# A change to a kernel

A Trainium2 kernel in raw Bass. Each change is traced through the code before it is run; then its result is given, and at the end why.

## The inputs

From the reference program:

~~~python
kernel_name = 'mk_adaln_d1_jaxref_r4_04c994'
~~~

The reference program's inputs, by name, type and shape:

~~~text
L0_attn_hidden_states: float32 [4, 512, 512]
L0_attn_Wq: float32 [512, 384]
L0_attn_Wk: float32 [512, 384]
L0_attn_Wv: float32 [512, 768]
L0_attn_Wa: float32 [512, 6]
L0_attn_Wb: float32 [512, 6]
L0_attn_Wg: float32 [512, 768]
L0_attn_Wo: float32 [768, 512]
L0_attn_conv_wq: float32 [384, 4]
L0_attn_conv_wk: float32 [384, 4]
L0_attn_conv_wv: float32 [768, 4]
L0_attn_A_log: float32 [6]
L0_attn_dt_bias: float32 [6]
L0_attn_norm_weight: float32 [128]
L0_ffn_w_gate: float32 [2048, 512]
L0_ffn_w_up: float32 [2048, 512]
L0_ffn_w_down: float32 [512, 2048]
L0_c: float32 [4, 512]
L0_wmod: float32 [512, 3072]
~~~

## The kernel

This version passes the check below. Parts that the changes do not touch are left out, as marked.

~~~python
import itertools
import numpy as np
import concourse.bass as bass
from concourse import mybir
NB, SEQ, D, H, DK, DV, FF = 4, 512, 512, 6, 64, 128, 2048
NS = SEQ // 128
HEADS = [0, 2, 4, 1, 3, 5]
EPS = 1e-5
NT1 = 19
CONSTS = ["ident", "SG", "LE", "CH0", "CH1"]
def constants():
    i = np.arange(128)
# ... lines 13 to 27 left out
        for half in range(2):
# ... lines 29 to 39 left out
    pick = np.zeros((128, 3, 32), np.float32)
# ... lines 41 to 45 left out
def build(nc, x, W1, cw, dtb, alog, nw, Wo, cT, wmod, wg, cst, out):
# ... lines 47 to 49 left out
    def at(off, shape, dt=f32):
        names[0] += 1
        n = 4
        for s in shape[1:]:
            n *= s
        assert off % 32 == 0 and off + n <= 229216, (off, n)
        return nc.alloc_sbuf_tensor_at(f"t{names[0]}", shape, dt, offset=off)
# ... lines 57 to 59 left out
        def new(self, shape, dt=f32):
            n = 4
            for s in shape[1:]:
                n *= s
            t = at(self.p, shape, dt)
            self.p += (n + 31) // 32 * 32
            return t
    scrU = nc.dram_tensor("scrU", (16, 128, 15, 128), f32).ap()
# ... lines 68 to 71 left out
    M = Map(16384)
    NC_ = len(CONSTS) * 128
    NX = NC_ + 512 + 256 + 192
    cs = M.new([128, NX + 104])
    C = {n: cs[:, i * 128:(i + 1) * 128] for i, n in enumerate(CONSTS)}
# ... lines 77 to 79 left out
    epsc, onec, halves = cs[:, NX:NX + 1], cs[:, NX + 1:NX + 2], cs[:, NX + 2:NX + 4]
    fold = cs[:, NX + 4:NX + 8]
    pick = cs[:, NX + 8:NX + 104].rearrange("p (m c) -> p m c", m=3)
    ident = C["ident"]
# ... lines 84 to 88 left out
    g, beta, br, rk, EGR, glo = (M.new([128, 16, H]) for _ in range(6))
# ... lines 90 to 99 left out
    Hhi, Hlo = A_.new([128, NB, 4, SEQ], f32r), A_.new([128, NB, 4, SEQ], f32r)
# ... lines 101 to 104 left out
    Y = [A_.new([128, SEQ]) for _ in range(2)]
    O = [A_.new([128, SEQ]) for _ in range(3)]
    Am = A_.new([128, NS, 24, 32])
    EI = [A_.new([128, H, 64]) for _ in range(4)]
    Ab = [A_.new([128, H, 64]) for _ in range(2)]
    GMT = [A_.new([128, H, 32]) for _ in range(2)]
    P_at = [top - (4 - i) * 12288 for i in range(4)]
    nAp, Pp = at(P_at[1], [128, 3, 32, 32]), at(P_at[2], [128, 3, 32, 32])
# ... lines 113 to 118 stand in the diff
    S_ = Map(p_off)
    X = [S_.new([128, D]) for _ in range(4)] + O[2:3]
    XN = [S_.new([128, D]) for _ in range(2)] + O[0:2]
    wm, modn = [S_.new([128, 4, 512])], S_.new([128, 2, D])
    wm.append(S_.new([128, 4, 512]))
    sgn, cTt = S_.new([4, D]), S_.new([128, 4, 32])
    S_.p = P_at[3]
    HF = [S_.new([128, SEQ]) for _ in range(4)]
# ... lines 127 to 129 left out
    Wearly = [at(e_off + i * 2048, [128, 4, 128], f32r) for i in range(4)]
    WH, WL = Whi + Wearly[0:2], Wlo + Wearly[2:4]
    ab = at(am_off, [12, NB * SEQ])
    zt = at(am_off + 8192, [128, 16, 12])
    z2, z3, z4, z5, kq2 = (at(am_off + 8960 + i * 384, [128, 16, H]) for i in range(5))
    B_ = Map(top)
    S = B_.new([128, NB * 3, 128])
    Sg = B_.new([128, H, 128])
    GMh, GMl = B_.new([128, H, 64], f32r), B_.new([128, H, 64], f32r)
    U = [B_.new([128, 9, 128]) for _ in range(2)]
    Eb = B_.new([128, H, 64])
    assert B_.p <= top + 32768
    B_.p = top + 32768
    PAT = [B_.new([128, H, 128]) for _ in range(2)]
    EXb, EXq = B_.new([128, 3, 2, 64]), B_.new([128, 3, 2, 64])
    QgT = [B_.new([128, 3, 128]) for _ in range(2)]
    KgT = B_.new([128, 3, 128])
    Kd = [B_.new([128, 3, 2, 64]) for _ in range(2)]
    Xs, dl = B_.new([128, H, 128]), B_.new([128, H, 128])
# ... lines 149 to 156 stand in the diff
    wol_off = B_.p
    Wot = B_.new([128, H, D])
    Wol = at(wol_off, [128, H, D], f32r)
    gaB = B_.new([128, 2, D])
    XN1 = [B_.new([128, D]) for _ in range(2)]
    YB = [B_.new([128, D]) for _ in range(2)]
    assert B_.p <= 229216, B_.p
    yb_off = B_.p - 8192
    c0 = Map(p_off - 3 * NB * SEQ * 4)
# ... lines 166 to 200 left out
    PSt = nc.alloc_psum_tensor("ps", [128, 8, 512], f32)
    def bank(i):
        return PSt[:, i, :]
# ... lines 204 to 210 left out
    def sem(name):
        if name not in sems:
            sems[name] = nc.alloc_semaphore(name)
        return sems[name]
    def at_least(tok):
        return sem(tok[0]), tok[1]
    plan, count = [], {}
    def step(kind, **f):
        f["kind"] = kind
        plan.append(f)
        return f
    def tick(name, by=1):
        count[name] = count.get(name, 0) + by
        return name, count[name]
# ... lines 225 to 262 left out
    def take():
        p = pairs["n"] % 2 if last_pair is None else last_pair
        pairs["n"] += 1
        return p, pairs["free"][p]
    def pfree(p, tok):
        pairs["free"][p] = tok
    def k2_sum(half):
        p, free = take()
# ... lines 271 to 354 left out
        p, free = take()
        step("k2_turn", bank=4 + 2 * p, free=free)
        pfree(p, ("v_k2", 4))
    def late_mods():
        for r in (2, 3, 4, 5):
            p, free = take()
            step("mod_row", r=r, bank=4 + 2 * p, free=free)
            if r < 4:
                step("load_mod", r=r + 2)
            pfree(p, ("v_mod", r + 1))
            yield
            p, free = take()
            if r % 2:
                step("mod_gate", r=r, n=r // 2 - 1, bank=4 + 2 * p, free=free)
                pfree(p, ("v_gn", 5 * (r // 2 - 1) + 3))
            else:
                step("mod_turn", r=r, n=1 + r // 2, dst=1 + r // 2, bank=4 + 2 * p, free=free)
                pfree(p, tick("v_turn"))
            yield
# ... lines 374 to 377 left out
    def inverse_1(s):
# ... lines 379 to 387 left out
        for w in range(4):
            u = 4 * s + w
            if w % 2 == 0:
                p, free = take()
            step("inv_exp", u=u, bank=4 + 2 * p + w % 2, free=free)
            if w % 2:
                pfree(p, ("a_iexp", u + 1))
# ... lines 395 to 397 left out
        yield
        for w in range(4):
            u = 4 * s + w
            p, free = take()
            step("inv_kk", u=u, p=p, free=free)
# ... lines 403 to 429 stand in the diff
    def merge(s):
        for w in range(5):
            if w < 4:
                p, free = take()
                step("merge_a", u=4 * s + w, p=p, free=free)
                pfree(p, tick("a_mg", 2))
            if w:
                p, free = take()
                step("merge_b", u=4 * s + w - 1, p=p, free=free)
                pfree(p, tick("v_mg", 2))
            yield
    lanes = [[(0, 1, k_stage()), (4, 2, inverse_1(0)), (4, 2, inverse_1(1)), (4, 2, inverse_1(2)),
# ... lines 442 to 449 stand in the diff
            return False
        return len(lane[0]) < 5 or made[lane[0][3]] >= lane[0][4]
    def begin(now):
        for l, lane in enumerate(lanes):
            if running[l] is None and due(lane, now):
                running[l] = lane.pop(0)
            left[l] = running[l][1] if running[l] else 0
    def side(l, n=99):
        while running[l] and left[l] and n:
            left[l] -= 1
            n -= 1
            if next(running[l][2], "end") == "end":
                running[l] = None
                if due(lanes[l], slot):
                    running[l] = lanes[l].pop(0)
# ... lines 465 to 468 left out
    stored = {}
# ... lines 470 to 472 left out
        stored[(tile, b)] = o_free[o]
# ... lines 474 to 482 left out
        p, free = take()
        step(kind, u=u, p=p, free=free)
# ... lines 485 to 501 left out
    for n, tile in enumerate(tile_seq):
        for b in range(4):
# ... lines 504 to 519 left out
            if tile >= 9:
# ... lines 521 to 524 left out
                a = tick("a_gate")
                release(i, a)
                tail_of(o, a, tile, b)
            else:
                y = ys["n"] % 2
                step("conv_in", j=3 + tile, bank=i, done=t, y=y, n=ys["n"], tap=tap)
                tick("a_conv")
                put_out()
                for k in range(3):
                    step("conv_tap", j=3 + tile, bank=i, y=y, tap=tap, d=k)
                left[1] = min(left[1], 2)
                tap += 1
                release(i, tick("v_tap", 3))
                ys["n"] += 1
# ... lines 539 to 550 stand in the diff
    gate_free = [bank_free[i] for i in range(4)]
    step("load_u", u=1, used=proj_of[3])
    step("load_wo")
    step("load_g", u=0)
    step("load_g", u=1)
    step("load_xb", u=0)
    step("load_xb", u=1)
    def setup_b(u):
        if u == 0:
            for b in range(2):
                p, free = take()
                step("gate_pair", b=b, bank=4 + 2 * p, free=free)
                pfree(p, tick("a_grow"))
                yield
            yield
# ... lines 566 to 728 left out
    def kcols(u):
        p, c = place(u)
        return kT[:, :, p, c, :]
# ... lines 732 to 774 left out
    def sync(e):
# ... lines 776 to 789 left out
        for st in plan:
            kind = st["kind"]
            if kind == "setup":
                load_x(0)
                e.dma_start(cTt[:, :, :], cT).then_inc(sem("d_cT"), 16)
# ... lines 795 to 816 left out
            elif kind == "store_u":
                o, b = st["o"], st["b"]
                e.wait_ge(*at_least(st["act"]))
                e.dma_start(scrU.rearrange("(s b) p j t -> b j p s t", b=4)[b, st["tile"]],
# ... lines 821 to 829 left out
            elif kind == "inv2_load":
                e.wait_ge(sem("d_a0"), 512)
                e.wait_ge(sem("d_a1"), 512)
                e.wait_ge(sem("v_gn"), 10)
                e.wait_ge(sem("v_turn"), 4)
# ... lines 835 to 840 stand in the diff
                for i in range(3):
                    e.dma_start(blocks[128 * i:128 * i + 128], Pp[:, i, :, :]).then_inc(sem("d_pp"), 16)
# ... lines 843 to 849 stand in the diff
                                scrP[s, k * 24:k * 24 + 24].rearrange("h c t -> c h t")).then_inc(sem(f"d_pin{s}"), 16)
            elif kind == "load_u":
                u = st["u"]
                p, c = place(u)
                if u < 2:
                    e.wait_ge(*at_least(st["used"]))
                    e.wait_ge(sem("v_mg"), final["v_mg"])
                else:
                    e.wait_ge(sem("rec_x"), u - 1)
                    e.wait_ge(sem("pr_kq"), u - 1)
# ... lines 860 to 862 left out
                for half in range(2):
                    e.dma_start(U[u % 2][:, :, 64 * half:64 * half + 64],
                                scrU[u // 4 * 4 + 2 * p + half, :, 0:9,
                                     c % 2 * 64:c % 2 * 64 + 64]).then_inc(sem(f"d_u{u % 2}"), 16)
# ... lines 867 to 905 left out
            elif kind == "load_xf":
                n = st["n"]
                b, s = CT[n]
                if n == 0:
                    e.wait_ge(sem("pr_kq"), 16)
# ... lines 911 to 934 left out
    def tensor(e):
        def mm(o, l, r_, start, stop):
            return e.matmul(o, l, r_, start=start, stop=stop, skip_group_check=True)
# ... lines 938 to 941 left out
        def tr(o, i, idn):
            return e.transpose(o, i, idn)
        for st in plan:
# ... lines 945 to 964 left out
            elif kind == "mod_gate":
# ... lines 966 to 968 left out
                mm(bank(st["bank"])[0:4, :], fold, modn[:, r % 2, :], True, True).then_inc(sem("mod_fold"), 1)
            elif kind == "turn_x":
# ... lines 971 to 978 left out
                t.then_inc(sem("tr"), 1)
# ... lines 980 to 989 left out
            elif kind == "gates":
                e.wait_ge(sem("v_ab"), 4)
                e.wait_ge(*at_least(st["free"]))
                for u in range(16):
                    p, c = place(u)
                    t = tr(bank(4 + 2 * st["p"])[:, u * 12:u * 12 + 12],
                           ab[:, (8 * p + c) * 128:(8 * p + c) * 128 + 128], ident[0:12, 0:12])
                t.then_inc(sem("gt"), 1)
            elif kind == "k2":
# ... lines 999 to 1001 left out
                for m in range(3):
                    for g_ in (2 * half, 2 * half + 1):
                        t = mm(bank(st["bank"])[32 * g_:32 * g_ + 32, :], pick[:, m, :], K2[g_ % 3][:, m, :],
                               m == 0, m == 2)
                t.then_inc(sem("k2"), 1)
            elif kind == "k2_turn":
                e.wait_ge(*at_least(st["free"]))
                e.wait_ge(sem("a_k2c"), 2)
# ... lines 1010 to 1015 stand in the diff
                e.wait_ge(*at_least(st["free"]))
                e.wait_ge(sem("d_cst"), 16)
                e.wait_ge(sem("v_g"), 1)
                for n, w_ in enumerate(("LE", "SG", "CH0", "CH1")):
                    t = mm(bk[:, n * 96:n * 96 + 96], C[w_], rhs, n == 0, True)
                t.then_inc(sem("sums"), 1)
            elif kind == "inv_exp":
# ... lines 1023 to 1028 left out
                mm(o, IDr[:, :], bc(lbh[:, u, :], 2, [128, H, 64]), True, False)
                mm(o, IDr[:, :], bc(lbl[:, u, :], 2, [128, H, 64]), False, False)
                mm(o, C["LE"], IG[u % 8][:, :, :], False, True).then_inc(sem("inv_g"), 1)
# ... lines 1032 to 1064 left out
            elif kind == "gate_pair":
# ... lines 1066 to 1069 left out
                mm(bank(st["bank"]), selp[:, b * 128:(b + 1) * 128], gnat[:, 0, :], True, True).then_inc(sem("grow"), 1)
            elif kind == "gate_row":
# ... lines 1072 to 1075 left out
                mm(bank(st["bank"]), sel[:, b * 128:(b + 1) * 128], gnat[:, 1, :], True, True).then_inc(sem("grow"), 1)
# ... lines 1077 to 1086 left out
            elif kind == "pr_exp":
# ... lines 1088 to 1091 left out
                mm(o, IDr[:, :], bc(ABr[:, :], 1, [128, H, 64]), True, False)
                mm(o, SGr[:, :], GMh[:, :, :], False, False)
                mm(o, SGr[:, :], GMl[:, :, :], False, True).then_inc(sem("pr_g"), 1)
                for m in range(3):
                    t = tr(bank(5 + 2 * p)[:, m * 128:m * 128 + 128], EXq[:, m, :, :].rearrange("p a t -> p (a t)"), ident)
                t.then_inc(sem("pr_q"), 1)
            elif kind == "pr_kq":
                u, p = st["u"], st["p"]
                e.wait_ge(*at_least(st["free"]))
                e.wait_ge(sem(f"d_u{u % 2}"), 32 * (u // 2 + 1))
                for m in range(3):
# ... lines 1103 to 1113 stand in the diff
                if u:
                    e.wait_ge(sem("a_dl"), u)
                else:
                    for tok in gate_free:
                        e.wait_ge(*at_least(tok))
                    e.wait_ge(sem("v_mg"), final["v_mg"])
                for m in range(3):
                    for par in range(2):
                        e.matmul(PSt[:, par, m * 128:m * 128 + 128], U[u % 2][:, 3 + par * 3 + m, :], ident,
# ... lines 1123 to 1230 left out
    def scalar(e):
        def act(o, i, f, **kw):
            return e.activation(o, i, f, **kw)
        def stat(u, n, name):
            act(rs[:, u:u + 1], mv[:, u, 1:2], ACT.Ln, bias=epsc).then_inc(sem(name), 1)
            e.wait_ge(sem(name), 2 * n + 1)
            act(rs[:, u:u + 1], rs[:, u:u + 1], ACT.Exp, scale=-0.5).then_inc(sem(name), 1)
        def modulate(n, i_sh, i_sc, u, bk, dst, name):
            for k in range(4):
                t = act(dst[:, k, :], bank(bk)[:, k * 128:(k + 1) * 128], ACT.Identity,
                        scale=modT[:, i_sc, k, u % 4:u % 4 + 1], bias=modT[:, i_sh, k, u % 4:u % 4 + 1])
# ... lines 1242 to 1244 left out
        for st in plan:
            kind = st["kind"]
            if kind == "setup":
                e.wait_ge(sem("d_cT"), 16)
# ... lines 1249 to 1259 left out
            elif kind == "mod":
                b, k = st["b"], st["k"]
                i = 4 * b + k
                e.wait_ge(sem("tr"), 4 * b + 4)
# ... lines 1264 to 1270 left out
                act(Hhi[:, b, k, :], HF[k][:, :], ACT.Copy).then_inc(sem("a_hi"), 1)
            elif kind == "split_w":
# ... lines 1273 to 1276 left out
                act(WH[h][:, :, :], Wraw[j % 2][:, :, :], ACT.Copy).then_inc(sem("a_whi"), 1)
            elif kind in ("conv_y", "conv_in"):
# ... lines 1279 to 1283 left out
                if kind == "conv_y":
# ... lines 1285 to 1288 left out
                    act(Y[tap_ % 2][:, 1:SEQ], bank(st["bank"])[:, 0:SEQ - 1], ACT.Copy,
                        scale=cwt[:, j, 2:3]).then_inc(sem("a_conv"), 1)
                else:
# ... lines 1292 to 1295 left out
                    act(Y[st["y"]][:, :], bank(st["bank"]), ACT.Copy, scale=cwt[:, j, 3:4]).then_inc(sem("a_conv"), 1)
# ... lines 1297 to 1306 left out
            elif kind == "gates":
# ... lines 1308 to 1312 left out
                act(z2[:, :, :], z2[:, :, :], ACT.Exp, scale=-1.0).then_inc(sem("a_z"), 1)
                act(z4[:, :, :], zt[:, :, 6:12], ACT.Exp, scale=-1.0).then_inc(sem("a_z"), 1)
# ... lines 1315 to 1323 left out
            elif kind == "k2_square":
                g_ = st["g"]
                e.wait_ge(sem("a_ksi"), 2 * (g_ // 2) + 2)
                if g_ < 2:
                    e.wait_ge(sem("p_lo"), 16)
                if g_ == 3:
                    e.wait_ge(sem("k2"), 1)
                half = 4 * (g_ % 2)
                act(K2[g_ % 3][:, :, :].rearrange("p m (c t) -> p m c t", c=4), kT[:, :, g_ // 2, half:half + 4, :],
                    ACT.Square).then_inc(sem("a_k2sq"), 1)
            elif kind == "k2":
                half = st["half"]
# ... lines 1336 to 1341 stand in the diff
                e.wait_ge(sem("a_k2"), 1)
                act(rk[:, :, :], z2[:, :, :], ACT.Exp, scale=-0.5).then_inc(sem("a_k2"), 1)
            elif kind == "inv_exp":
                u = st["u"]
                if u >= 4:
# ... lines 1347 to 1349 left out
                e.wait_ge(sem("inv_g"), u + 1)
# ... lines 1351 to 1356 left out
            elif kind == "inv_kk":
# ... lines 1358 to 1362 left out
                for c in range(2):
                    q = slice(64 * c + 32, 64 * c + 64)
                    act(Am[q, s, w * 6:w * 6 + 6, :], Ab[u % 2][q, :, 0:32], ACT.Copy).then_inc(sem("a_am"), 1)
            elif kind == "merge_a":
                u, p = st["u"], st["p"]
                e.wait_ge(sem("merge_a"), u + 1)
                for c in range(2):
                    q = slice(64 * c, 64 * c + 32)
                    act(evict(u)[q, :, :], PSt[q, 4 + 2 * p + c, 0:192].rearrange("p (h t) -> p h t", h=6),
                        ACT.Copy).then_inc(sem("a_mg"), 1)
            elif kind == "gate_pair":
# ... lines 1374 to 1376 left out
                act(gaB[:, b, :], bank(st["bank"]), ACT.Copy).then_inc(sem("a_grow"), 1)
            elif kind == "gate_row":
# ... lines 1379 to 1382 left out
                act(gbB[:, b, :], bank(st["bank"]), ACT.Copy).then_inc(sem("a_grow"), 1)
            elif kind == "split_wo":
# ... lines 1385 to 1391 left out
                act(w_, w_, ACT.Copy, scale=nwt[:, 0:1]).then_inc(sem("a_wo"), 1)
                e.wait_ge(sem("a_wo"), 2 * n + 1)
                act(wh_, w_, ACT.Copy).then_inc(sem("a_wo"), 1)
            elif kind == "pr_exb":
# ... lines 1396 to 1402 left out
                for dst, src in ((EXb, EGR[:, u, :]), (EXq, EX[:, 0, u, :])):
                    act(dst[:, :, :, :], bc(src.rearrange("p (a m) -> p m a", a=2), 3, [128, 3, 2, 64]),
                        ACT.Copy).then_inc(sem("a_exb"), 1)
# ... lines 1406 to 1412 left out
            elif kind == "rec_d":
# ... lines 1414 to 1417 left out
                act(heads(dl[:, :, :]), pair(0), ACT.Copy).then_inc(sem("a_dl"), 1)
# ... lines 1419 to 1424 left out
            elif kind == "po_ln":
                u = st["u"]
                e.wait_ge(sem("v_ms"), u + 1)
                if u:
                    e.wait_ge(sem("v_os"), u)
                act(rso[:, :], ssq[:, u % 2, :], ACT.Ln, scale=1.0 / 128).then_inc(sem("a_pn"), 1)
                e.wait_ge(sem("a_pn"), 2 * u + 1)
                act(rso[:, :], rso[:, :], ACT.Exp, scale=-0.5).then_inc(sem("a_pn"), 1)
            elif kind == "po_tr":
# ... lines 1434 to 1437 left out
                act(OZh[:, :, :], OZ[:, :, :], ACT.Copy).then_inc(sem("a_ozh"), 1)
# ... lines 1439 to 1442 left out
            elif kind == "split_ff":
# ... lines 1444 to 1451 left out
                act(Ghi[j % 4][:, :, :], Graw[:, :, :], ACT.Copy).then_inc(sem("a_ghi"), 1)
# ... lines 1453 to 1462 left out
            elif kind == "c_split":
# ... lines 1464 to 1467 left out
                elif n == 8:
                    e.wait_ge(sem("v_oz"), 16)
                    e.wait_ge(sem("v_ms"), 16)
# ... lines 1471 to 1473 left out
                act(norm_out(n)[0], HF2[n % 2][:, :, :], ACT.Copy).then_inc(sem("a_chi"), 1)
# ... lines 1475 to 1481 left out
                act(SI[n % 2][:, :], bank(st["bank"]), ACT.Silu).then_inc(sem("a_si"), 1)
            elif kind == "gu_up":
# ... lines 1484 to 1489 left out
                act(FH[st["f"]][:, :], GF[:, :], ACT.Copy).then_inc(sem("a_fh"), 1)
    def vector(e):
        def tt(o, a, b, op):
            return e.tensor_tensor(o, a, b, op)
# ... lines 1494 to 1497 left out
        def stats(u, slot_, src, n, name):
            if n >= 2:
                e.wait_ge(sem(name + "aggr"), n - 1)
            e.bn_stats(st6[:, slot_, :], src).then_inc(sem(name + "bn"), 1)
# ... lines 1502 to 1504 left out
        for st in plan:
# ... lines 1506 to 1509 left out
            elif kind == "norm":
                n = st["n"]
                if 2 <= n:
# ... lines 1513 to 1515 left out
                    if i >= 4:
                        e.wait_ge(sem("tr"), i - 3)
                    ts(XN[i % 4][:, :], X[i % 5][:, :], mv[:, u, 0:1], rs[:, u:u + 1], ALU.subtract,
                       ALU.mult).then_inc(sem("v_xn"), 1)
# ... lines 1520 to 1530 left out
                e.tensor_copy(modn[:, r % 2, :], bank(st["bank"])).then_inc(sem("v_mod"), 1)
            elif kind == "mod_turn":
                e.wait_ge(sem("turn"), st["n"] + 1)
                dst = modT[:, st["dst"], :, :].rearrange("p k b -> p (k b)")
                if st["dst"] % 2:
                    ts(dst, bank(st["bank"])[:, 0:16], 1.0, None, ALU.add, None).then_inc(sem("v_turn"), 1)
                else:
                    e.tensor_copy(dst, bank(st["bank"])[:, 0:16]).then_inc(sem("v_turn"), 1)
            elif kind == "mod_gate":
                r, n = st["r"], st["n"]
                src = bank(st["bank"])[0:4, :]
# ... lines 1542 to 1545 left out
                ts(sgn[:, :], src, 0.0, 2.0, ALU.is_ge, ALU.mult).then_inc(sem("v_gn"), 1)
                e.wait_ge(sem("v_gn"), k + 1)
                ts(sgn[:, :], sgn[:, :], -1.0, None, ALU.add, None).then_inc(sem("v_gn"), 1)
                e.wait_ge(sem("v_gn"), k + 2)
                tt(gnat[:, n, :], src, sgn[:, :], ALU.mult).then_inc(sem("v_gn"), 1)
# ... lines 1551 to 1553 left out
                tt(gnat[:, n, :], gnat[:, n, :], sgn[:, :], ALU.mult).then_inc(sem("v_gn"), 1)
# ... lines 1555 to 1564 left out
            elif kind == "conv":
# ... lines 1566 to 1568 left out
                for d in (1, 2):
                    e.scalar_tensor_tensor(yy[:, d + 1:SEQ], p_[:, 0:SEQ - d - 1], cwt[:, j, 2 - d:3 - d],
                                           yy[:, d + 1:SEQ], ALU.mult, ALU.add).then_inc(sem("v_tap"), 1)
                    e.wait_ge(sem("v_tap"), 3 * tap_ + d)
                e.scalar_tensor_tensor(kT[:, j, b // 2, :, 64 * (b % 2):64 * (b % 2) + 64], chunks(p_),
                                       cwt[:, j, 3:4], chunks(yy[:, :]), ALU.mult, ALU.add).then_inc(sem("v_tap"), 1)
            elif kind == "conv_tap":
# ... lines 1576 to 1581 left out
                e.scalar_tensor_tensor(yy[:, d + 1:SEQ], p_[:, 0:SEQ - d - 1], cwt[:, j, 2 - d:3 - d],
                                       yy[:, d + 1:SEQ], ALU.mult, ALU.add).then_inc(sem("v_tap"), 1)
            elif kind == "gates":
                e.wait_ge(sem("d_cst"), 16)
                e.tensor_copy(SGr[:, :], C["SG"]).then_inc(sem("v_cr"), 1)
                e.tensor_copy(IDr[:, :], ident).then_inc(sem("v_cr"), 1)
# ... lines 1588 to 1594 left out
                tt(zt[:, :, 0:6], zt[:, :, 0:6], bc(dtbt[:, :], 1, sh), ALU.add).then_inc(sem("v_z"), 1)
                e.wait_ge(sem("a_z"), 4)
                ts(z4[:, :, :], z4[:, :, :], 1e30, 1.0, ALU.min, ALU.add).then_inc(sem("v_z"), 1)
                ts(nexpA[:, :], nexpA[:, :], -1.0, None, ALU.mult, None).then_inc(sem("v_z"), 1)
                e.wait_ge(sem("v_z"), 2)
                e.reciprocal(beta[:, :, :], z4[:, :, :]).then_inc(sem("v_z"), 1)
                e.wait_ge(sem("a_z"), 5)
                e.scalar_tensor_tensor(z3[:, :, :], zt[:, :, 0:6], 0.0, z2[:, :, :], ALU.max,
                                       ALU.add).then_inc(sem("v_z"), 1)
                e.wait_ge(sem("v_z"), 5)
                tt(g[:, :, :], z3[:, :, :], bc(nexpA[:, :], 1, sh), ALU.mult).then_inc(sem("v_g"), 1)
# ... lines 1606 to 1608 left out
                tt(glo[:, :, :], g[:, :, :], ghi[:, :, :].bitcast(f32), ALU.subtract).then_inc(sem("v_g"), 1)
            elif kind == "k2_turn":
                e.wait_ge(sem("k2"), 3)
                src = bank(st["bank"]).rearrange("p (i c g m a) -> p g i c a m", i=2, c=2, g=4, a=2)
                dst = kq2[:, :, :].rearrange("p (g i v c) (a m) -> p v g i c a m", g=2, i=2, v=2, a=2)
# ... lines 1614 to 1619 left out
            elif kind == "k2_log":
                e.wait_ge(sem("a_k2"), 1)
# ... lines 1622 to 1627 left out
                tt(lbl[:, :, :], z3[:, :, :], lbh[:, :, :].bitcast(f32), ALU.subtract).then_inc(sem("v_lb"), 1)
                e.wait_ge(sem("a_k2"), 2)
                tt(br[:, :, :], beta[:, :, :], rk[:, :, :], ALU.mult).then_inc(sem("v_br"), 1)
            elif kind == "sums":
# ... lines 1632 to 1637 left out
                tt(EGR[:, :, :], EX[:, 0, :, :], rk[:, :, :], ALU.mult).then_inc(sem("v_ex"), 1)
            elif kind == "inv_kk":
# ... lines 1640 to 1647 left out
                e.scalar_tensor_tensor(Ab[u % 2][:, :, :].rearrange("p (a m) t -> p a (m t)", a=2),
                                       PSt[:, 4 + 2 * p:6 + 2 * p, 0:192], -1.0,
                                       EI[u % 4][:, :, :].rearrange("p (a m) t -> p a (m t)", a=2), ALU.mult,
                                       ALU.mult).then_inc(sem("v_ab6"), 1)
# ... lines 1652 to 1658 left out
            elif kind in ("inv2_mul", "inv2_add"):
# ... lines 1660 to 1664 left out
                if kind == "inv2_mul":
                    if i == 0:
                        e.wait_ge(sem("d_nap"), 48)
                        e.wait_ge(sem("v_fill"), 4)
                        e.wait_ge(sem("k2"), 3)
                    else:
                        e.wait_ge(sem("v_i2a"), i)
                    tt(t_, bc(Pp[:, :, j, j:32], 2, sh), bc(nAp[:, :, j, 0:j], 3, sh), ALU.mult).then_inc(sem("v_i2m"), 1)
                else:
                    e.wait_ge(sem("v_i2m"), i + 1)
                    tt(Pp[:, :, 0:j, j:32], Pp[:, :, 0:j, j:32], t_, ALU.add).then_inc(sem("v_i2a"), 1)
            elif kind == "merge_b":
# ... lines 1677 to 1679 left out
                for c in range(2):
                    q, w_ = slice(64 * c, 64 * c + 32), slice(64 * c + 32, 64 * c + 64)
                    e.tensor_copy(P[q, s, w * 6:w * 6 + 6, w_],
                                  PSt[q, 4 + 2 * p + c, 0:192].rearrange("p (h t) -> p h t", h=6)).then_inc(sem("v_mg"), 1)
# ... lines 1684 to 1693 left out
            elif kind == "pr_tr":
# ... lines 1695 to 1697 left out
                e.wait_ge(sem(f"d_u{u % 2}"), 32 * (u // 2 + 1))
                if u:
                    e.wait_ge(sem("rec_x"), u)
                e.scalar_tensor_tensor(KgT[:, :, :], bank(4 + 2 * p)[:, 0:384].rearrange("p (m t) -> p m t", m=3), -1.0,
                                       kcols(u), ALU.mult, ALU.mult)
# ... lines 1703 to 1705 left out
                tt(Kd[u % 2][:, :, :, :], bank(5 + 2 * p)[:, 0:384].rearrange("p (m a t) -> p m a t", m=3, a=2), decay, ALU.mult).then_inc(sem("v_kd"), 1)
            elif kind == "pr_exp":
                u, p = st["u"], st["p"]
                e.wait_ge(sem("pr_q"), u + 1)
                e.wait_ge(sem("a_pexp"), u + 1)
                tt(QgT[u % 2][:, :, :].rearrange("p m t -> p (m t)"), bank(5 + 2 * p)[:, 0:384],
                   U[u % 2][:, 0:3, :].rearrange("p m t -> p (m t)"), ALU.mult).then_inc(sem("v_prep"), 1)
# ... lines 1713 to 1723 stand in the diff
                else:
                    e.wait_ge(sem("p_zero"), 3)
                for half in range(2):
                    q = slice(64 * half, 64 * half + 64)
                    t = tt(heads(PAT[u % 2][:, :, :])[q, :, :, q],
                           PSt[q, 4 + 2 * p:6 + 2 * p, 0:192].rearrange("p a (m t) -> p a m t", m=3),
                           heads(Eb[:, :, :])[q, :, :, :], ALU.mult)
                t.then_inc(sem("v_pat"), 1)
            elif kind == "rec_x":
# ... lines 1733 to 1736 left out
                tt(heads(Xs[:, :, :]), pair(0), bc(br[:, u, :].rearrange("p (a m) -> p a m", a=2), 3, [128, 2, 3, 128]),
                   ALU.mult).then_inc(sem("v_x"), 1)
            elif kind == "rec_s":
# ... lines 1740 to 1743 left out
                tt(heads(S[:, 6 * pp:6 * pp + 6, :]), heads(Sg[:, :, :]), pair(2 + p), ALU.add).then_inc(sem("v_s"), 1)
            elif kind == "po_sq":
                u = st["u"]
                e.wait_ge(sem("a_sq"), u + 1)
                if u >= 2:
# ... lines 1749 to 1756 stand in the diff
                if u:
                    e.wait_ge(sem("po_tr"), u)
                tt(heads(OS[:, :, :]), pair(1), bc(rso[:, :].rearrange("p (a m) -> p a m", a=2), 3, [128, 2, 3, 128]),
                   ALU.mult).then_inc(sem("v_os"), 1)
            elif kind == "po_tr":
# ... lines 1762 to 1766 left out
                tt(OZ[:, :, :].rearrange("p h t -> p (h t)"), run(2 + p), UG[u % 2][:, :, :].rearrange("p h t -> p (h t)"),
                   ALU.mult).then_inc(sem("v_oz"), 1)
            elif kind == "po_wo":
                yg_at[st["u"]] = st["p"]
            elif kind == "po_yg":
# ... lines 1772 to 1777 left out
                tt(YB[u % 2][:, :], bank(4 + 2 * yg_at[u]), gaB[:, place(u)[0], :], ALU.mult).then_inc(sem("v_yg"), 1)
# ... lines 1779 to 1782 left out
            elif kind == "po_xn":
# ... lines 1784 to 1787 left out
                ts(XN1[u % 2][:, :], YB[u % 2][:, :], mv[:, u, 0:1], rs[:, u:u + 1], ALU.subtract,
                   ALU.mult).then_inc(sem("v_xn1"), 1)
# ... lines 1790 to 1796 left out
            elif kind == "c_split" and st["n"] % 2:
# ... lines 1798 to 1800 left out
                tt(lo, HF2[n % 2][:, :, :], hi.bitcast(f32), ALU.subtract).then_inc(sem("v_clo"), 1)
# ... lines 1802 to 1814 left out
            elif kind == "gu_up":
# ... lines 1816 to 1820 left out
                tt(GF[:, :], bank(st["bank"]), SI[n % 2][:, :], ALU.mult).then_inc(sem("v_gf"), 1)
# ... lines 1822 to 1826 left out
                tt(FL[st["f"]][:, :], GF[:, :], FH[st["f"]][:, :].bitcast(f32), ALU.subtract).then_inc(sem("v_fl"), 1)
            elif kind == "down":
# ... lines 1829 to 1838 left out
                    e.tensor_copy(ya(b, s), bank(st["bank"])).then_inc(sem("v_y"), 1)
                elif q < NG - 1:
                    e.wait_ge(sem("v_y"), 16 * (q - 1) + k + 1)
                    tt(ya(b, s), bank(st["bank"]), ya(b, s), ALU.add).then_inc(sem("v_y"), 1)
                else:
                    e.wait_ge(sem("p_out"), 2 * k + 2)
                    tt(xo(b, s), bank(st["bank"]), gbB[:, b, :], ALU.mult).then_inc(sem("v_y"), 1)
                    e.wait_ge(sem("v_y"), 16 * q + k + 1)
                    tt(ya(b, s), ya(b, s), xo(b, s), ALU.add).then_inc(sem("out_x"), 1)
    def gpsimd(e):
        done, newest = {}, []
        def in_order():
            if newest:
                e.wait_ge(*at_least(newest[0]))
        def signal(ins, name):
            done[name] = done.get(name, 0) + 1
            newest[:] = [(name, done[name])]
            ins.then_inc(sem(name), 1)
        for st in plan:
            kind = st["kind"]
            if kind == "mod":
                b, k = st["b"], st["k"]
                e.wait_ge(sem("a_hi"), 4 * b + k + 1)
                in_order()
                signal(e.tensor_tensor(Hlo[:, b, k, :], HF[k][:, :], Hhi[:, b, k, :].bitcast(f32), ALU.subtract), "p_lo")
            elif kind == "inv_gm":
                u = st["u"]
                if u == 0:
                    e.wait_ge(sem("v_g"), 1)
                    e.wait_ge(sem("tr"), 16)
                    e.wait_ge(sem("d_cst"), 16)
                if u >= 8:
                    e.wait_ge(sem("inv_g"), u - 7)
# ... lines 1872 to 1887 stand in the diff
                for tok in st["used"]:
                    e.wait_ge(*at_least(tok))
                in_order()
                signal(e.memset(S[:, :, :], 0.0), "p_zero")
                in_order()
                signal(e.memset(PAT[0][:, :, :], 0.0), "p_zero")
                in_order()
                signal(e.memset(PAT[1][:, :, :], 0.0), "p_zero")
            elif kind == "split_wo":
                n = st["n"]
                e.wait_ge(sem("a_wo"), 2 * n + 2)
                in_order()
                signal(e.tensor_tensor(Wol[:, 2 * n:2 * n + 2, :], Wot[:, 2 * n:2 * n + 2, :],
                                Woh[:, 2 * n:2 * n + 2, :].bitcast(f32), ALU.subtract), "p_wo")
            elif kind == "pr_gm":
# ... lines 1903 to 1905 left out
                else:
                    e.wait_ge(*at_least(st["used"]))
                sh = [128, H, 64]
                in_order()
                signal(e.tensor_tensor(GMh[:, :, :], bc(within, 1, sh), bc(ghi[:, u, :].bitcast(f32), 2, sh),
# ... lines 1911 to 1921 stand in the diff
                if before(u):
                    e.wait_ge(sem("v_s"), before(u))
                else:
                    e.wait_ge(sem("p_zero"), 1)
                if u:
                    e.wait_ge(sem("v_s"), u)
                e.wait_ge(sem("v_ex"), 1)
                in_order()
                decay = GC[:, :, u, :]
                signal(e.tensor_tensor(heads(Sg[:, :, :]), heads(S[:, 6 * pp:6 * pp + 6, :]),
                                       bc(decay, 3, [128, 2, 3, 128]), ALU.mult), "p_sg")
# ... lines 1933 to 2020 left out
~~~

## The check

Each version is built for the chip and then run in the instruction-level simulator with its race detector on. The run must end, and the outputs must be finite and agree with the reference within bounds. A version can fail by a data race, a semaphore race, a deadlock, NaN or inf, wrong values, a read of memory that it has not written, or a refusal by the build. The simulator fills memory that was never written with NaN and refuses most reads of bytes that still belong to an earlier tile.

## Change 1, to the kernel above

~~~diff
--- before.py
+++ after.py
@@ -113,6 +113,10 @@
     tmp = A_.new([128, 768])
     K2 = [at(P_at[3] + i * 6144, [128, 3, 512]) for i in range(2)] + [A_.new([128, 3, 512])]
     kq = tmp[:, 0:512]
+    QS = [at(P_at[3], [128, 6, SEQ]), at(P_at[0], [128, 6, SEQ])]
+    QQ = [[QS[0][:, g_, :] for g_ in range(4)], [QS[1][:, g_, :] for g_ in range(4)],
+          [QS[g_ // 2][:, 4 + g_ % 2, :] for g_ in range(4)]]
+    qsum, q_eps = QQ[0][0], beta
     IG = [at(P_at[0] + i * 1536, [128, H, 64]) for i in range(8)]
     assert A_.p <= 229216, A_.p
     p_off = top - NS * 24 * 128 * 4
@@ -149,8 +153,7 @@
     UG = [B_.new([128, H, 128]) for _ in range(2)]
     O2, OS, OZ = (B_.new([128, H, 128]) for _ in range(3))
     OZh, OZl = B_.new([128, H, 128], f32r), B_.new([128, H, 128], f32r)
-    Q2 = B_.new([128, 3, 128])
-    QN, ssq = B_.new([128, 2, H]), B_.new([128, 2, H])
+    ssq = B_.new([128, 2, H])
     rso = B_.new([128, H])
     XB = [B_.new([128, D]) for _ in range(2)]
     Woh = B_.new([128, H, D], f32r)
@@ -403,27 +406,43 @@
             pfree(p, ("v_ab6", u + 1))
             made["kk"] = u + 1
             yield
+    cleared = {}
+    def clear(s):
+        step("clear_p", s=s)
+        cleared[s] = tick("p_pz")
+    def q_norms():
+        step("q_square")
+        yield
+        yield
+        yield
+        p, free = take()
+        step("q_sum", bank=4 + 2 * p, free=free)
+        pfree(p, ("a_k2c", 3))
+        yield
+        p, free = take()
+        step("q_turn", bank=4 + 2 * p, free=free)
+        pfree(p, ("a_k2", 3))
+        yield
+        clear(3)
+        clear(0)
     def inverse_2():
         yield
         step("inv2_load")
         for _ in range(4):
             yield
         for i in range(31):
-            if i == 8:
-                step("clear_p", s=3)
-                step("clear_p", s=0)
             step("inv2_mul", i=i)
             yield
             step("inv2_add", i=i)
             yield
-        step("clear_p", s=1)
+        clear(1)
         yield
         step("inv2_store")
-        step("clear_p", s=2)
+        clear(2)
         for _ in range(3):
             yield
         for s in range(4):
-            step("inv2_back", s=s)
+            step("inv2_back", s=s, cleared=cleared[s])
         for _ in range(3):
             yield
         made["inverse"] = 1
@@ -442,8 +461,8 @@
               (4, 2, inverse_1(3)), (0, 2, merge(0), "inverse", 1), (0, 2, merge(1)), (0, 2, merge(2)),
               (0, 2, merge(3))],
              [(0, 3, inverse_2(), "kk", 16)],
-             [(0, 1, late_mods())]]
-    running, left = [None] * 3, [0] * 3
+             [(0, 1, late_mods())], [(21, 1, q_norms())]]
+    running, left = [None] * 4, [0] * 4
     slot = 0
     def due(lane, now):
         if not lane or lane[0][0] > now:
@@ -539,12 +558,12 @@
                 late_out.append((y, tap, tile, b))
             if n == 14:
                 start_b(b)
-            for l in (2, 0, 1):
+            for l in (2, 3, 0, 1):
                 side(l)
             slot += 1
     while any(running) or any(lanes):
         begin(99)
-        for l in range(3):
+        for l in range(4):
             side(l)
     n_proj = count["proj"]
     step("table", set="natural_log_exp_and_others")
@@ -835,6 +854,19 @@
                 blocks = scrA.rearrange("s b t i -> (s b) t i")
                 for i in range(3):
                     e.dma_start(nAp[:, i, :, :], blocks[128 * i:128 * i + 128]).then_inc(sem("d_nap"), 16)
+            elif kind == "q_square":
+                e.wait_ge(sem("inv_g"), 16)
+                e.wait_ge(sem("k2"), 2)
+                for m in range(3):
+                    for b in range(4):
+                        e.wait_ge(*at_least(stored[(m, b)]))
+                        src = scrU.rearrange("(s b) p j t -> b j p s t", b=4)[b, m]
+                        for g_ in range(2):
+                            dst = QQ[m][b // 2 * 2 + g_].rearrange("p (s c a t) -> p s c a t", s=2, c=2, a=2)
+                            for s in range(2):
+                                e.dma_start(dst[:, s, :, b % 2, :],
+                                            src[:, 2 * g_ + s, :].rearrange("p (c t) -> p c t", c=2)).then_inc(
+                                    sem("d_cT"), 16)
             elif kind == "inv2_store":
                 e.wait_ge(sem("v_i2a"), 31)
                 blocks = scrP.rearrange("s b c t -> (s b) c t")
@@ -843,7 +875,7 @@
             elif kind == "inv2_back":
                 s = st["s"]
                 e.wait_ge(sem("d_pp"), 48)
-                e.wait_ge(sem("p_pz"), (2, 3, 4, 1)[s])
+                e.wait_ge(*at_least(st["cleared"]))
                 for k in range(4):
                     q = slice(32 * k, 32 * k + 32)
                     e.dma_start(P[q, s, :, q],
@@ -1010,6 +1042,19 @@
                 for i in range(4):
                     t = tr(bank(st["bank"])[:, 128 * i:128 * i + 128], kq[:, 128 * i:128 * i + 128], ident)
                 t.then_inc(sem("k2"), 1)
+            elif kind == "q_sum":
+                e.wait_ge(*at_least(st["free"]))
+                e.wait_ge(sem("p_q2"), 2)
+                for m in range(3):
+                    for g_ in range(4):
+                        t = mm(bank(st["bank"])[32 * g_:32 * g_ + 32, :], pick[:, m, :], QQ[m][g_], m == 0, m == 2)
+                t.then_inc(sem("k2"), 1)
+            elif kind == "q_turn":
+                e.wait_ge(*at_least(st["free"]))
+                e.wait_ge(sem("a_k2c"), 3)
+                for i in range(4):
+                    t = tr(bank(st["bank"])[:, 128 * i:128 * i + 128], qsum[:, 128 * i:128 * i + 128], ident)
+                t.then_inc(sem("k2"), 1)
             elif kind == "sums":
                 bk = bank(4 + 2 * st["p"])
                 rhs = g[:, :, :].rearrange("p u h -> p (u h)")
@@ -1103,11 +1148,8 @@
                     for half in range(2):
                         for par in range(2):
                             q = slice(64 * par, 64 * par + 64)
-                            mm(PSt[64 * half:64 * half + 64, 4 + 2 * p + par, m * 64:m * 64 + 64],
-                               kcols(u)[q, m, 64 * half:64 * half + 64], U[u % 2][q, m, 64 * half:64 * half + 64], m == 0, True)
-                e.wait_ge(sem("p_q2"), u + 1)
-                for m in range(3):
-                    t = mm(bank(4 + 2 * p)[:, 192 + 2 * m:194 + 2 * m], Q2[:, m, :], halves, False, True)
+                            t = mm(PSt[64 * half:64 * half + 64, 4 + 2 * p + par, m * 64:m * 64 + 64],
+                                   kcols(u)[q, m, 64 * half:64 * half + 64], U[u % 2][q, m, 64 * half:64 * half + 64], m == 0, True)
                 t.then_inc(sem("pr_kq"), 1)
             elif kind == "rec_v":
                 u = st["u"]
@@ -1336,6 +1378,20 @@
                 rows = slice(64 * half, 64 * half + 64)
                 e.wait_ge(sem("k2"), half + 1)
                 act(kq[rows, :], bank(st["bank"])[rows, :], ACT.Copy).then_inc(sem("a_k2c"), 1)
+            elif kind == "q_sum":
+                e.wait_ge(sem("k2"), 4)
+                act(qsum, bank(st["bank"]), ACT.Copy).then_inc(sem("a_k2c"), 1)
+            elif kind == "q_turn":
+                e.wait_ge(sem("k2"), 5)
+                e.wait_ge(sem("v_br"), 1)
+                src = bank(st["bank"]).rearrange("p (i c g m a) -> p g i c a m", i=2, c=2, g=4, a=2)
+                dst = q_eps[:, :, :].rearrange("p (g i v c) (a m) -> p v g i c a m", g=2, i=2, v=2, a=2)
+                for v_ in range(2):
+                    for g_ in range(2):
+                        for c in range(2):
+                            t = act(dst[:, v_, g_, :, c, :, :], src[:, 2 * v_ + g_, :, c, :, 0:3], ACT.Copy,
+                                    scale=128.0 * EPS * DK)
+                t.then_inc(sem("a_k2"), 1)
             elif kind == "k2_log":
                 e.wait_ge(sem("v_k2"), 4)
                 act(z2[:, :, :], kq2[:, :, :], ACT.Ln).then_inc(sem("a_k2"), 1)
@@ -1713,11 +1769,6 @@
             elif kind == "pr_kq":
                 u, p = st["u"], st["p"]
                 e.wait_ge(sem("pr_kq"), u + 1)
-                if u >= 2:
-                    e.wait_ge(sem("v_ms"), u - 1)
-                e.tensor_scalar(QN[:, u % 2, :].rearrange("p (a m) -> p m a", a=2),
-                                bank(4 + 2 * p)[:, 192:198].rearrange("p (m a) -> p m a", a=2), 128.0 * EPS * DK, None,
-                                ALU.mult).then_inc(sem("v_qn"), 1)
                 e.wait_ge(sem("a_pexp"), u + 1)
                 if u >= 2:
                     e.wait_ge(sem("rec_o"), u - 1)
@@ -1749,8 +1800,8 @@
                     e.wait_ge(sem("a_pn"), 2 * u - 2)
                 e.tensor_reduce(ssq[:, u % 2, :], O2[:, :, :], mybir.AxisListType.X, ALU.add).then_inc(sem("v_red"), 1)
                 e.wait_ge(sem("v_red"), u + 1)
-                e.wait_ge(sem("v_qn"), u + 1)
-                tt(ssq[:, u % 2, :], ssq[:, u % 2, :], QN[:, u % 2, :], ALU.add).then_inc(sem("v_ms"), 1)
+                e.wait_ge(sem("a_k2"), 3)
+                tt(ssq[:, u % 2, :], ssq[:, u % 2, :], q_eps[:, u, :], ALU.add).then_inc(sem("v_ms"), 1)
             elif kind == "po_os":
                 u = st["u"]
                 e.wait_ge(sem("a_pn"), 2 * u + 2)
@@ -1872,16 +1923,19 @@
                 sh = [128, H, 64]
                 in_order()
                 signal(e.tensor_tensor(IG[u % 8][:, :, :], bc(later, 1, sh), bc(g[:, u, :], 2, sh), ALU.mult), "p_ig")
+            elif kind == "q_square":
+                e.wait_ge(sem("d_cT"), 16 + 48 * 16)
+                for q_ in QS:
+                    in_order()
+                    signal(e.tensor_tensor(q_[:, :, :], q_[:, :, :], q_[:, :, :], ALU.mult), "p_q2")
             elif kind == "clear_p":
                 s = st["s"]
-                if s == 0:
-                    e.wait_ge(sem("inv_g"), 16)
-                elif s == 1:
+                if s == 1:
                     e.wait_ge(sem("v_i2m"), 31)
                 elif s == 2:
                     e.wait_ge(sem("d_pp"), 48)
                 else:
-                    e.wait_ge(sem("k2"), 2)
+                    e.wait_ge(sem("k2"), 5)
                 in_order()
                 signal(e.memset(P[:, s, :, :], 0.0), "p_pz")
             elif kind == "clear_b":
@@ -1911,11 +1965,6 @@
                                        ALU.mult), "p_gm")
                 in_order()
                 signal(e.tensor_tensor(GMl[:, :, :], bc(within, 1, sh), bc(glo[:, u, :], 2, sh), ALU.mult), "p_gm")
-                e.wait_ge(sem(f"d_u{u % 2}"), 32 * (u // 2 + 1))
-                if u:
-                    e.wait_ge(sem("pr_kq"), u)
-                in_order()
-                signal(e.tensor_tensor(Q2[:, :, :], U[u % 2][:, 0:3, :], U[u % 2][:, 0:3, :], ALU.mult), "p_q2")
             elif kind == "rec_x":
                 u = st["u"]
                 pp = place(u)[0]
~~~

### Trace

1. Hunks in order.
- Layout: `QS[0]` at `P_at[3]`, `QS[1]` at `P_at[0]`; `QQ` slices; `qsum` is `QS[0][:,0,:]`; `q_eps` is `beta`.
- B map: `Q2` and `QN` removed, so later buffers move down.
- Plan: `clear`, `cleared`, new generator `q_norms`, `inv2_back` carries a token.
- Lanes: fourth lane from slot 21, order `(2, 3, 0, 1)`.
- Sync: `q_square`, 48 DMAs on `d_cT`; `inv2_back` wait.
- Tensor: `q_sum`, `q_turn` on `k2`; `pr_kq` loses its norm matmuls.
- Scalar: `q_sum` (`a_k2c`), `q_turn` (`a_k2`).
- Vector: `QN` write and `v_qn` removed; `po_sq` reads `q_eps`.
- GPSIMD: `q_square` (`p_q2`), `clear_p` waits; per-step `Q2` removed.

2. Bytes of the new buffers. `[128, 6, SEQ]` fp32 is 6*512*4 = 12288 bytes per partition, exactly one P slot. `QS[0]` lies over `K2[0]`, `K2[1]` (2*6144) and the earlier `HF`; `QS[1]` lies over `IG` (8*1536 = 12288) and the earlier `X`, `XN`. Slots 1 and 2 hold `nAp` and `Pp` and are not touched. Could the DMAs overwrite live `IG` or `K2`? `e.wait_ge(sem("inv_g"), 16)` follows the last matmul that reads `IG`, and `e.wait_ge(sem("k2"), 2)` follows the second half sum, which reads `K2[2]` and `K2[0]`. Matmuls complete in program order by the Trainium skill's page on TensorE, so the two counts cover all earlier readers. Closed.

3. DMA count and coverage. 3 m * 4 b * 2 g_ * 2 s = 48, each 16. The GPSIMD wait is `16 + 48 * 16` = 784, the initial cT load plus all of them. Since it is the full total, it cannot pass with one DMA outstanding. First trip m=0, b=0, g_=0, s=0: dst is `QQ[0][0]`, columns 0:64 and 128:192, from tokens 0:128. Middle m=1, b=2, g_=1, s=0: `QQ[1][3]`, a=0, tokens 256:384. Last m=2, b=3, g_=1, s=1: `QQ[2][3]` = `QS[1][:,5,:]`, a=1, c=0,1 at columns 320:384 and 448:512. Each of twelve 512-column rows receives b%2 = 0 and 1, s = 0, 1, so both buffers are fully written. The setup wait on `d_cT` at 16 precedes everything that leads to `inv_g` 16.

4. Is the column order that of K2? K2 group g holds p = g//2, chunks 4*(g%2) to +3, token position 64*(b%2)+t. The new destination is group `b // 2 * 2 + g_`, chunk 2*s+c inside it, from source block `2 * g_ + s`, so chunk 4*g_+2*s+c. They agree. `scrU` j index 0 to 2 is q, as `U[..][:, 0:3]` in `pr_exp` uses it.

5. DRAM order. Each read waits on `at_least(stored[(m, b)])`, where `stored[(tile, b)] = o_free[o]`. The code that sets this token is left out; its use as the freeing token of an O buffer fits a store completion. The sync step must also come after the three q tiles' `store_u`. `tile_seq` is left out, so this placement cannot be verified.

6. Blocking question. Sync and GPSIMD both stop at `q_square` until `inv_g` reaches 16. If the last `inv_gm` or `inv_exp` stood later in the plan than slot 21, GPSIMD would wait for its own later work: a hang. `k_stage` starts at slot 0, `inverse_1(0)` may start at 4 with two advances per slot. Four generators, with four yields in the kk loop and about three before, give about 28 advances or 14 slots, so near 18 if `k_stage` ends near slot 4. Both generators are partly left out. Slot 21 is consistent, not proved; this is the open risk.

7. Sums. `q_sum` waits `p_q2` 2, so both squares are done. In-place GPSIMD multiply is fp32 SBUF, each core on its own partitions. Output rows `32*g_` to +32 are separate quadrants; start at m=0 clears only that bank and quadrant, and m=1, 2 accumulate. K=128, N=512 fills one bank. `k2` goes 3 to 4. Scalar copies into `qsum` after `k2` 4, so `QQ[0][0]` is no longer read by matmuls. The transposes wait `a_k2c` 3; bank reuse is released by `("a_k2c", 3)`. This requires `k2_turn` and its two copies earlier in the plan; lane 0 runs `k_stage` first.

8. Scalar `q_turn`. Transposed columns are (i c) by (g m a), m=16; `0:3` is taken. u = 8*g+4*i+2*v+c and source group 2*v+g match `place` as `load_u` uses it (u//4 selects the token block, c%2 the half). Eight instructions with three free dims cover 16*6 entries: 8*(2*2*3) = 96. ScalarE is strict FIFO, and the last one increments `a_k2` to 3. The destination is `beta`; its printed last reader is `br = beta * rk`, and `v_br` 1 is awaited. `v_br` depends on `a_k2` 2, so `k2_log` must precede `q_turn` in the plan; it does if it lies in `k_stage` or early in lane 0. Any reader of `beta` in left-out lines is not visible.

9. Value. The old `QN` was the per-head sum of q squared times 128*EPS*DK. The new copy applies the same scale to the pick sum. `rk` is formed from the same pick sum with an unscaled `Ln`, so pick is a plain sum there. `ssq[:, u % 2, :]` and `q_eps[:, u, :]` are both [128, 6] in (a m) order.

10. Clears. Slots 3 and 0 fall in the `else`: `k2` 5, after the transposes that read `qsum`, so all reads of both QS buffers are past. `tick("p_pz")` runs in plan order, as does the GPSIMD count, so tokens match whatever the interleaving. Could `cleared[0]` be missing? `q_norms` ends on its sixth advance, about slot 26. `inverse_2` needs about 70 advances at no more than 3 per slot after kk 16, so its `inv2_back` is far later. Closed.

11. Removed waits. `pr_kq` now increments on the last of its 12 products; `t` is assigned in that loop. The GPSIMD waits on `d_u` and `pr_kq` guarded only the `Q2` access; GMh keeps `st["used"]`, Sg keeps `v_s`. The vector wait on `v_ms` guarded QN. ssq reuse keeps `a_pn` at 2u-2. No printed wait on `v_qn` remains, and `p_q2` is awaited only at 2.

12. Layout shift. 1536+64 = 1600 bytes go, so ssq, rso, `XB`, `Woh`, `Wot`, `gaB`, `XN1` and `YB` move down. They then alias slightly different A-phase bytes, and C-phase buffers alias different B-phase ones. Offsets stay multiples of 32. `load_u`'s wait on final `v_mg` orders sync's following loads after the merges. Other guards of shifted buffers are left out; a race is possible but nothing printed shows one.

13. Weighing. No printed line gives a fault. The riskiest new access is the DMA into slots 0 and 3, closed by `inv_g` 16 and `k2` 2, with `k2` 5 before the clears. What remains is plan placement at slot 21 (hang) and the 1600-byte shift (race), both resting on left-out lines. The forecast is a pass.

Verdict before the run: it passes the check (chance of passing: 68 in 100).

### Result

The version passed the check.

## Why change 1 passed

A near version read memory that it had not written, or went out of bounds:

~~~text
RuntimeError: Attempt to read data for sbuf tensor t67_115 (id: 72) accessed memory that's potentially conflicting with
  - t55_103 (line 56, 
~~~

From that version to this one:

~~~diff
--- before.py
+++ after.py
@@ -114,8 +114,7 @@
     K2 = [at(P_at[3] + i * 6144, [128, 3, 512]) for i in range(2)] + [A_.new([128, 3, 512])]
     kq = tmp[:, 0:512]
-    QQ = [[at(P_at[3 - 3 * m_] + g_ * 2048, [128, SEQ]) for g_ in range(4)] for m_ in range(2)]
-    QQ.append([at(P_at[3 * (g_ < 2)] + 8192 + g_ % 2 * 2048, [128, SEQ]) for g_ in range(4)])
-    QS = [at(P_at[3], [128, 4 * SEQ]), at(P_at[0], [128, 4 * SEQ]), at(P_at[3] + 8192, [128, 2 * SEQ]),
-          at(P_at[0] + 8192, [128, 2 * SEQ])]
+    QS = [at(P_at[3], [128, 6, SEQ]), at(P_at[0], [128, 6, SEQ])]
+    QQ = [[QS[0][:, g_, :] for g_ in range(4)], [QS[1][:, g_, :] for g_ in range(4)],
+          [QS[g_ // 2][:, 4 + g_ % 2, :] for g_ in range(4)]]
     qsum, q_eps = QQ[0][0], beta
     IG = [at(P_at[0] + i * 1536, [128, H, 64]) for i in range(8)]
@@ -864,5 +863,5 @@
                         src = scrU.rearrange("(s b) p j t -> b j p s t", b=4)[b, m]
                         for g_ in range(2):
-                            dst = QQ[m][b // 2 * 2 + g_][:, :].rearrange("p (s c a t) -> p s c a t", s=2, c=2, a=2)
+                            dst = QQ[m][b // 2 * 2 + g_].rearrange("p (s c a t) -> p s c a t", s=2, c=2, a=2)
                             for s in range(2):
                                 e.dma_start(dst[:, s, :, b % 2, :],
@@ -1046,8 +1045,8 @@
             elif kind == "q_sum":
                 e.wait_ge(*at_least(st["free"]))
-                e.wait_ge(sem("p_q2"), 4)
+                e.wait_ge(sem("p_q2"), 2)
                 for m in range(3):
                     for g_ in range(4):
-                        t = mm(bank(st["bank"])[32 * g_:32 * g_ + 32, :], pick[:, m, :], QQ[m][g_][:, :], m == 0, m == 2)
+                        t = mm(bank(st["bank"])[32 * g_:32 * g_ + 32, :], pick[:, m, :], QQ[m][g_], m == 0, m == 2)
                 t.then_inc(sem("k2"), 1)
             elif kind == "q_turn":
@@ -1382,5 +1381,5 @@
             elif kind == "q_sum":
                 e.wait_ge(sem("k2"), 4)
-                act(qsum[:, :], bank(st["bank"]), ACT.Copy).then_inc(sem("a_k2c"), 1)
+                act(qsum, bank(st["bank"]), ACT.Copy).then_inc(sem("a_k2c"), 1)
             elif kind == "q_turn":
                 e.wait_ge(sem("k2"), 5)
@@ -1929,5 +1928,5 @@
                 for q_ in QS:
                     in_order()
-                    signal(e.tensor_tensor(q_[:, :], q_[:, :], q_[:, :], ALU.mult), "p_q2")
+                    signal(e.tensor_tensor(q_[:, :, :], q_[:, :, :], q_[:, :, :], ALU.mult), "p_q2")
             elif kind == "clear_p":
                 s = st["s"]
~~~

The easiest place to break is the names under which the q bytes are written and read. The DMAs of `q_square` fill `QQ`, while the Pool multiply reads whole buffers of `QS`. It holds because `QS = [at(P_at[3], [128, 6, SEQ]), at(P_at[0], [128, 6, SEQ])]` makes two tensors and every `QQ` entry is a slice of one, such as `QS[0][:, g_, :]`. Loads, multiply, sums and `qsum` then share a name.

The near version made separate tensors over the same bytes: twelve `[128, SEQ]` ones for `QQ` and four wider ones for `QS`. Its multiply `q_[:, :]` read a `QS` name whose bytes had been written under `QQ` names. The message refuses a read of `t67` because of `t55`. In that version twelve `QQ` tensors precede the first `QS`, and 67 - 55 = 12, so `t55` is likely `QQ[0][0]` and `t67` likely `QS[0]`; the message is cut off.

The rule is the check's, as stated with the kernel and seen in the message: most reads of bytes that belong to another tile under a new name are refused, this multiply's among them. On a chip both versions address the same bytes (not run).

Reuse of the older bytes is held by `inv_g` 16 and `k2` 2, and the clears of slots 3 and 0 by `k2` 5.

The trace in hindsight. The forecast was right. One clause of step 6 is too wide: `inv_gm` runs on GPSIMD, but `inv_exp` is printed only for the tensor and scalar engines, so a late `inv_exp` would not by itself make GPSIMD wait for its own later work. Step 3 came nearest to the deciding point: it counts 48 loads and finds both buffers fully written, but never asks under which tensor name. Step 1's "`QQ` slices" holds the answer without using it. Step 6's estimate of "near 18" is a guess over left-out generators; the result settles that no hang occurs in the simulator. Steps 5 and 8 rest on left-out lines for the plan order and for `place`, and step 12 for the guards of the 1600-byte shift; the run found no race or wrong value there.

To carry over. When a change loads a buffer in pieces and then processes it whole, check that the pieces are slices of the one tensor that is read, not separate tensors placed at the same addresses.
